# Phase-boundary overlap: early first source transpose, late-step source transposes, and border sums ahead of the final row gathers

A Trainium2 kernel in raw Bass, reviewed for correctness before it was run.

## The reference

~~~python
import numpy as np
import jax
import jax.numpy as jnp
def _softmax(x, axis=-1):
    return jax.nn.softmax(x, axis=axis)
def _gelu(x):
    return jax.nn.gelu(x, approximate=True)
def _silu(x):
    return jax.nn.silu(x)
def _sigmoid(x):
    return jax.nn.sigmoid(x)
def _layernorm(x, axis=-1, eps=1e-05):
    m = jnp.mean(x, axis=axis, keepdims=True)
    v = jnp.var(x, axis=axis, keepdims=True)
    return (x - m) / jnp.sqrt(v + eps)
def _scatter_add(tgt, idx, src, axis=0):
    return tgt.at[idx].add(src)
def _segment_sum(src, seg, n):
    return jax.ops.segment_sum(src, seg, n)
kernel_name = 'mk_gnn_resnorm_d2_gnn_r8_7613c3'
def setup_inputs(seed: int=0):
    np.random.seed(seed)
    _w = jnp.asarray
    def _rec_inputs():
        import jax
        import jax.numpy as jnp
        _gk = jax.random.key(seed)
        x = -0.0009044 + 1 * jax.random.normal(jax.random.fold_in(_gk, 1), (12500, 32), jnp.float32)
        _s = jax.random.randint(jax.random.fold_in(_gk, 2), (100000,), 0, 12500, jnp.int32)
        _d = jax.random.randint(jax.random.fold_in(_gk, 3), (100000,), 0, 12500, jnp.int32)
        _loop = jnp.arange(12500, dtype=jnp.int32)
        src = jnp.concatenate([_s, _d, _loop])
        dst = jnp.concatenate([_d, _s, _loop])
        _o = jnp.argsort(dst, stable=True)
        src = src[_o]
        dst = dst[_o]
        edge_attr_32 = 0.000196303 + 1.00016 * jax.random.normal(jax.random.fold_in(_gk, 12), (212500, 32), jnp.float32)
        edge_type_86 = jax.random.randint(jax.random.fold_in(_gk, 14), (212500,), 0, 86, jnp.int32)
        return (x, src, dst, edge_attr_32, edge_type_86)
    x, src, dst, edge_attr_32, edge_type_86 = _rec_inputs()
    def _L0_gnn_setup():
        import jax, jax.numpy as jnp
        import numpy as np
        N_NODES = 6250
        N_EDGES = 100000
        X_DIM = 32
        E_DIM = 32
        HID = 64
        OUT = 32
        key = jax.random.key(seed)
        ks = jax.random.split(key, 6)
        x = jax.random.normal(ks[0], (N_NODES, X_DIM), dtype=jnp.float32)
        edge_index = jax.random.randint(ks[1], (2, N_EDGES), 0, N_NODES, dtype=jnp.int64)
        edge_attr = jax.random.normal(ks[2], (N_EDGES, E_DIM), dtype=jnp.float32)
        in_dim = 2 * X_DIM + E_DIM
        W1 = jax.random.normal(ks[3], (in_dim, HID), dtype=jnp.float32) * (1.0 / np.sqrt(in_dim))
        b1 = jnp.zeros((HID,), dtype=jnp.float32)
        W2 = jax.random.normal(ks[4], (HID, OUT), dtype=jnp.float32) * (1.0 / np.sqrt(HID))
        b2 = jnp.zeros((OUT,), dtype=jnp.float32)
        return {'x': x, 'edge_index': edge_index, 'edge_attr': edge_attr, 'W1': W1, 'b1': b1, 'W2': W2, 'b2': b2}
    _L0_gnn_all = _L0_gnn_setup()
    _L0_gnn_in = {k: v for k, v in _L0_gnn_all.items() if k in ('W1', 'b1', 'W2', 'b2')}
    del _L0_gnn_all
    def _L1_gnn_setup():
        import jax, jax.numpy as jnp
        import numpy as np
        N_NODES = 6250
        N_EDGES = 100000
        INP_DIM = 32
        OUT_DIM = 32
        ATTN_DIM = 32
        NUM_RELS = 86
        NUM_BASES = 16
        GAMMA = 0.0
        key = jax.random.key(seed)
        ks = jax.random.split(key, 12)
        return {'h': jax.random.normal(ks[0], (N_NODES, INP_DIM), jnp.float32), 'weight': jax.random.normal(ks[1], (NUM_BASES, INP_DIM, OUT_DIM), jnp.float32), 'w_comp': jax.random.normal(ks[2], (NUM_RELS, NUM_BASES), jnp.float32), 'self_loop_weight': jax.random.normal(ks[3], (INP_DIM, OUT_DIM), jnp.float32), 'A1_w': jax.random.normal(ks[4], (ATTN_DIM, INP_DIM), jnp.float32), 'A1_b': jax.random.normal(ks[5], (ATTN_DIM,), jnp.float32), 'A2_w': jax.random.normal(ks[6], (ATTN_DIM, INP_DIM), jnp.float32), 'A2_b': jax.random.normal(ks[7], (ATTN_DIM,), jnp.float32), 'rel_emb': jax.random.normal(ks[8], (NUM_RELS, ATTN_DIM), jnp.float32), 'src': jax.random.randint(ks[9], (N_EDGES,), 0, N_NODES, jnp.int32), 'dst': jax.random.randint(ks[10], (N_EDGES,), 0, N_NODES, jnp.int32), 'etype': jax.random.randint(ks[11], (N_EDGES,), 0, NUM_RELS, jnp.int32)}
    _L1_gnn_all = _L1_gnn_setup()
    _L1_gnn_in = {k: v for k, v in _L1_gnn_all.items() if k in ('weight', 'w_comp', 'self_loop_weight', 'A1_w', 'A1_b', 'A2_w', 'A2_b', 'rel_emb')}
    del _L1_gnn_all
    return {'x': x, 'src': src, 'dst': dst, 'edge_attr_32': edge_attr_32, 'edge_type_86': edge_type_86, 'L0_gnn_W1': _L0_gnn_in['W1'], 'L0_gnn_b1': _L0_gnn_in['b1'], 'L0_gnn_W2': _L0_gnn_in['W2'], 'L0_gnn_b2': _L0_gnn_in['b2'], 'L1_gnn_weight': _L1_gnn_in['weight'], 'L1_gnn_w_comp': _L1_gnn_in['w_comp'], 'L1_gnn_self_loop_weight': _L1_gnn_in['self_loop_weight'], 'L1_gnn_A1_w': _L1_gnn_in['A1_w'], 'L1_gnn_A1_b': _L1_gnn_in['A1_b'], 'L1_gnn_A2_w': _L1_gnn_in['A2_w'], 'L1_gnn_A2_b': _L1_gnn_in['A2_b'], 'L1_gnn_rel_emb': _L1_gnn_in['rel_emb']}
def reference(x, src, dst, edge_attr_32, edge_type_86, L0_gnn_W1, L0_gnn_b1, L0_gnn_W2, L0_gnn_b2, L1_gnn_weight, L1_gnn_w_comp, L1_gnn_self_loop_weight, L1_gnn_A1_w, L1_gnn_A1_b, L1_gnn_A2_w, L1_gnn_A2_b, L1_gnn_rel_emb):
    import jax
    import jax.numpy as jnp
    def _L0_gnn_ref(x, edge_index, edge_attr, W1, b1, W2, b2):
        import jax, jax.numpy as jnp
        import numpy as np
        N_NODES = 6250
        N_EDGES = 100000
        X_DIM = 32
        E_DIM = 32
        HID = 64
        OUT = 32
        num_nodes = x.shape[0]
        rol, col = (edge_index[0], edge_index[1])
        e_feat = jnp.concatenate([x[rol], x[col], edge_attr], axis=-1)
        h = jax.nn.relu(e_feat @ W1 + b1)
        v = h @ W2 + b2
        x_cand = jax.ops.segment_max(v, col, num_segments=num_nodes)
        return jnp.maximum(x_cand, x[:, -v.shape[-1]:])
    def _L1_gnn_ref(h, weight, w_comp, self_loop_weight, A1_w, A1_b, A2_w, A2_b, rel_emb, src, dst, etype):
        import jax, jax.numpy as jnp
        import numpy as np
        N_NODES = 6250
        N_EDGES = 100000
        INP_DIM = 32
        OUT_DIM = 32
        ATTN_DIM = 32
        NUM_RELS = 86
        NUM_BASES = 16
        GAMMA = 0.0
        E = src.shape[0]
        N = h.shape[0]
        x = h[src]
        y = h[dst]
        c = w_comp[etype]
        xb = jnp.einsum('ei,bio->ebo', x, weight)
        msg = jnp.einsum('eb,ebo->eo', c, xb)
        x_hat = x @ A1_w.T + A1_b
        y_hat = y @ A2_w.T + A2_b + rel_emb[etype]
        scale = jnp.sqrt(jnp.asarray(INP_DIM, h.dtype))
        a = jnp.tanh(jax.nn.relu(jnp.sum(x_hat * y_hat, axis=-1) / scale))
        a = jnp.where(a > GAMMA, a, jnp.zeros_like(a))
        nei = jax.ops.segment_sum(a[:, None] * msg, dst, num_segments=N)
        last_e = jax.ops.segment_max(jnp.arange(E, dtype=jnp.int32), dst, num_segments=N)
        last_e = jnp.clip(last_e, 0, E - 1)
        curr = h[src[last_e]] @ self_loop_weight
        in_deg = jax.ops.segment_sum(jnp.ones((E,), h.dtype), dst, num_segments=N)
        h_new = jnp.where((in_deg > 0)[:, None], nei + curr, jnp.zeros_like(nei))
        return jax.nn.relu(h_new)
    edge_index = jnp.stack([src, dst])
    x = _layernorm(x + _L0_gnn_ref(x, edge_index, edge_attr_32, L0_gnn_W1, L0_gnn_b1, L0_gnn_W2, L0_gnn_b2), axis=-1)
    x = _layernorm(x + _L1_gnn_ref(x, L1_gnn_weight, L1_gnn_w_comp, L1_gnn_self_loop_weight, L1_gnn_A1_w, L1_gnn_A1_b, L1_gnn_A2_w, L1_gnn_A2_b, L1_gnn_rel_emb, src, dst, edge_type_86), axis=-1)
    return x
_drawn_inputs = setup_inputs
def setup_inputs(seed=0):
    import zlib
    import numpy as np
    out = dict(_drawn_inputs(seed))
    spreads = {'L0_gnn_b1': (0.0, 0.1), 'L0_gnn_b2': (0.0, 0.1)}
    factors = {}
    for name, (base, spread) in spreads.items():
        noise = np.random.default_rng([zlib.crc32(name.encode()), seed]).standard_normal(out[name].shape)
        drawn = base * np.exp(spread * noise) if base else spread * noise
        out[name] = jnp.asarray(drawn.astype(out[name].dtype))
    for name, factor in factors.items():
        out[name] = (out[name] * factor).astype(out[name].dtype)
    return out
~~~

## The kernel before

This version passed the check below.

Parts that the change does not touch are left out, as marked.

~~~python
from contextlib import ExitStack
import numpy as np
import concourse.bass as bass
from concourse import mybir
P = 128
N_NODES, N_EDGES = 12500, 212500
F = 32
HID = 64
BASES = 16
STREAMS = 4
LEN = 512
TILES = LEN // P
SLOTS = STREAMS * TILES
STEPS = -(-N_EDGES // (STREAMS * LEN))
STEPS += -STEPS % 8
STREAM = STEPS * LEN
EDGES = STREAMS * STREAM
ROW = EDGES // P
NODE_COLS = -(-N_NODES // P)
NODES = P * NODE_COLS
CHUNK = 14
CHUNKS = NODE_COLS // CHUNK
GROUPS = [(a, min(a + 4, CHUNK)) for a in range(0, CHUNK, 4)]
SHIFT = 16384
SEARCH = 11
SEARCHES = (NODE_COLS + 1) // SEARCH
EARLY_COLS = 5 * SEARCH - 1
HALVES = [(0, 1024), (1024, ROW)]
PARTS = 3
KCH = BASES // 4
BIG = 3.0e38
EPS = 1e-5
PRE = 8
C_BANK = [(2, 3, 6)[n % 3] for n in range(SLOTS - 1)] + [3]
C_FREE = [max(m for m in range(-SLOTS, n) if C_BANK[m % SLOTS] == C_BANK[n]) + 1 for n in range(SLOTS)]
G_BUFS = 8
IN_FLIGHT = 3
TURNS = ((5, 6, 8, 9), 11, 0)
LATE_TURNS = ((9, 11, 13, 14), 15, 2)
ZERO = 2 * ROW
N_ZERO = EDGES * F // (P * ZERO)
LATE = 2 * STREAMS * LEN + G_BUFS * LEN + 2 * STREAMS * LEN
LATE = max(LATE, ZERO + 3 * ROW + ROW + 1 + (NODE_COLS + 1) * P // 2)
fp32, bf16, i32 = mybir.dt.float32, mybir.dt.bfloat16, mybir.dt.int32
ALU = mybir.AluOpType
ACT = mybir.ActivationFunctionType
AX = mybir.AxisListType
def bc(ap, shape, axis):
    return ap.unsqueeze(axis).broadcast_to(shape)
class Step:
# ... lines 51 to 58 left out
    def earlier(self, n):
        return self.i * (self.unroll // n) + self.off // n
    def exists(self):
        return not self.known or 0 <= self.at < STEPS
def run_steps(eng, body, unroll):
# ... lines 64 to 70 left out
def build(nc, t):
    ctx = ExitStack()
    with ctx:
        def sb(name, shape, dt=fp32):
            return ctx.enter_context(nc.sbuf_tensor(name, shape, dt))
        def dram(name, shape, dt=fp32):
            return nc.dram_tensor(name, shape, dt, kind="Internal").ap()
        def sem(name):
            return ctx.enter_context(nc.semaphore(name))
# ... lines 80 to 183 left out
        psum = ctx.enter_context(nc.psum_tensor("psum", [P, 8, 512], fp32))
# ... lines 185 to 256 left out
        N_CONST = 16
        N_SEARCH = 8
        block = ctx.enter_context(nc.Block())
        def wait_count(eng, s, semaphore, count):
            if s.known and count <= 0:
                return
            eng.wait_ge(semaphore, count)
            if not s.known and eng in waits_passed:
                eng.sem_inc(waits_passed[eng], 1)
        def wait_in(eng, s, semaphores, each=16):
# ... lines 267 to 269 left out
        def wait_step(eng, s, semaphore, each=1, lag=0, more=0):
            wait_count(eng, s, semaphore, (s.at - lag + 1) * each + more)
        found = [psum[:, 4 * u:4 * u + 4, :].rearrange("p b n -> p (b n)")[:, 0:ROW] for u in range(2)]
        rows_found = [psum[:, 4 * u + 3, 256:256 + NODE_COLS + 1] for u in range(2)]
# ... lines 274 to 287 left out
        def border_rows(eng, table, n):
            ends = table[EDGES - STREAMS:EDGES, 0:F]
            eng.dma_start(border[:, :, :], ends.partition_broadcast(P)).then_inc(border_in[n], 16)
        @block.sync
        def _(sp):
            def index_load0(s):
                wait_out(sp, s, gathered[0], 16 * SLOTS)
                sp.dma_start(src_idx[:, s.slot(PRE), :], idx_v[s.at]).then_inc(idx_in[0][s.slot(PRE)], 16)
            for off in range(PRE):
                index_load0(Step(PRE, 0, off))
# ... lines 298 to 323 left out
            def keep_load(n, s):
                wait_step(sp, s, scanned[n], lag=4)
                for g in range(STREAMS):
                    sp.dma_start(keep[F * g:F * g + F, s.slot(4), :],
                                 keep_v[s.at][g].partition_broadcast(F)).then_inc(keep_in[n][s.slot(4)], 16)
            def loads0(s):
                index = s.plus(PRE - 2)
                if index.exists() and (not s.known or index.at >= PRE):
                    index_load0(index)
                wait_step(sp, s, s_turned[0], lag=2)
                sp.dma_start(sp_in[:, s.slot(2)], spread_v[s.at]).then_inc(spread_in[0][s.slot(2)], 16)
                wait_step(sp, s, hid_done, each=2, lag=2)
                sp.dma_start(ea[:, s.slot(2), :], ea_v[s.at]).then_inc(ea_in[s.slot(2)], 16)
                keep_load(0, s)
            run_steps(sp, loads0, PRE)
            for u in range(2):
                sp.wait_ge(stored[0][u], 16 * (STEPS // 2))
            border_rows(sp, max_rows, 0)
            for c in range(CHUNKS):
                cols = slice(c * CHUNK, (c + 1) * CHUNK)
                sp.wait_ge(node_ready, c + 1)
                for k in range(4):
                    sp.dma_start(h_nodes[:, cols, k, :], h[:, cols, :]).then_inc(h_out, 16)
                sp.wait_ge(y_ready, c + 1)
                sp.dma_start(y_nodes[:, cols, :], y[:, cols, :]).then_inc(y_out, 16)
            sp.wait_ge(ends_in, 32)
            sp.wait_ge(y_spread, 16 * NODE_COLS)
            sp.dma_start(spread_heads, rows4[:, :]).then_inc(ends_out, 16)
            sp.wait_ge(ends_out, 32)
            def loads1(s):
                wait_out(sp, s, gathered[1], 16 * SLOTS)
                sp.dma_start(src_idx[:, s.slot(2), :], idx_v[s.at]).then_inc(idx_in[1][s.slot(2)], 16)
                wait_step(sp, s, onehot_ready, lag=2)
                sp.dma_start(types[:, s.slot(2)], type_v[s.at].partition_broadcast(P)
                             ).then_inc(types_in[s.slot(2)], 16)
                wait_step(sp, s, s_turned[1], lag=2)
                sp.dma_start(sp_in[:, s.slot(2)], spread_v[s.at]).then_inc(spread_in[1][s.slot(2)], 16)
                keep_load(1, s)
            run_steps(sp, loads1, 4)
            for u in range(4):
                sp.wait_ge(stored[1][u], 16 * (STEPS // 4))
            border_rows(sp, sum_rows, 1)
            for c in range(CHUNKS):
                cols = slice(c * CHUNK, (c + 1) * CHUNK)
                sp.wait_ge(node_ready, CHUNKS + c + 1)
                sp.dma_start(out_full[:, cols, :], agg[0:full, cols, :]).then_inc(result_out, 16)
                got = min((c + 1) * CHUNK, tail) - c * CHUNK
                if got > 0:
                    cols = slice(c * CHUNK, c * CHUNK + got)
                    sp.dma_start(out_tail[:, cols, :], agg[full:full + 1, cols, :]).then_inc(result_out, 16)
            sp.wait_ge(result_out, 16 * (CHUNKS + -(-tail // CHUNK)))
        @block.gpsimd
        def _(pool):
# ... lines 377 to 390 left out
            def gathers0(s):
                wait_in(pool, s, idx_in[0])
                wait_step(pool, s, x_turned[0], lag=PRE)
                for k in range(SLOTS):
                    gather(xg0[:, s.slot(PRE), k, :], t["x_dram"], src_idx[:, s.slot(PRE), k:k + 1],
# ... lines 396 to 409 left out
            for u in range(2):
                pool.wait_ge(stored[0][u], 16 * (STEPS // 2))
            for c in range(CHUNKS):
                for k in range(c * CHUNK, (c + 1) * CHUNK):
                    gather(agg[:, k, :], max_rows, last_i[:, k:k + 1], rows_got[0][c])
            for c in range(CHUNKS):
                pool.wait_ge(y_ready, c + 1)
                for k in range(c * CHUNK, (c + 1) * CHUNK):
                    scatter(spread, place_i[:, k:k + 1], y[:, k, :], y_spread)
            pool.wait_ge(y_out, 16 * CHUNKS)
            gather(rows4[:, :], y_dram, heads4[:, :], ends_in)
            pool.wait_ge(h_out, 4 * 16 * CHUNKS)
            def gathers1(s):
                wait_in(pool, s, idx_in[1])
# ... lines 424 to 430 left out
            for u in range(4):
                pool.wait_ge(stored[1][u], 16 * (STEPS // 4))
            for c in range(CHUNKS):
                if c >= 2:
# ... lines 435 to 440 left out
        def _(act):
# ... lines 442 to 446 left out
            for k in range(1, NODE_COLS + 1, 2):
                for q, (a, b) in enumerate(HALVES):
                    act.wait_ge(fetched[1], 2 * (k // 2) + q + 1)
                    if k > 1:
                        act.wait_ge(act_counted, 2 * (k // 2) + q - 1)
                    act.activation(counted[:, 1, a:b], found[1][:, a:b], ACT.Sign, bias=node_half[:, k:k + 1],
                                   scale=-1.0, accum_out=inside[:, q, k:k + 1]).then_inc(act_counted, 1)
            act.wait_ge(loaded, 16 * N_CONST)
            def store(n, s, tile, view):
                wait_step(act, s, o_ready[n])
                act.dma_start(view[s.at], tile).then_inc(stored[n][s.slot(len(stored[n]))], 16)
            def step0(s):
                u = s.slot(2)
                wait_step(act, s, x_turned[0])
# ... lines 461 to 472 left out
            def layer_norm(n):
                act.wait_ge(centred, n + 1)
                act.activation(node_c[:, :, :], node_b[:, :, :], ACT.Square).then_inc(squared, 1)
                act.wait_ge(var_ready, n + 1)
                act.activation(stat_b[:, :], stat_a[:, :], ACT.Sqrt, bias=eps[:, 0:1],
# ... lines 478 to 531 left out
            for c in range(CHUNKS):
                act.wait_ge(rows_got[1][c], 16 * CHUNK)
                if c > 0:
                    act.wait_ge(turned, CHUNKS + c)
                act.copy(y[:, 0:CHUNK, :], last_rows[:, c % 2, :, F:2 * F]).then_inc(picked, 1)
                turned_copy(CHUNKS + c)
                layer_norm(CHUNKS + c)
        @block.vector
        def _(dve):
# ... lines 541 to 556 left out
            def count(k):
                for q, (a, b) in enumerate(HALVES):
                    dve.wait_ge(fetched[0], 2 * (k // 2) + q + 1)
                    if k > 0:
                        dve.wait_ge(dve_counted, 2 * (k // 2) + q - 1)
                    dve.tensor_scalar(counted[:, 0, a:b], found[0][:, a:b], node_less[:, k:k + 1], None,
                                      ALU.is_lt, ALU.add, accum_out=inside[:, q, k:k + 1]
                                      ).then_inc(dve_counted, 1)
            def table_row(edge, out, a, b):
                link(dve.tensor_scalar(out, edge, float(STREAMS), None, ALU.mult))
# ... lines 567 to 570 left out
            def place_nodes(a, b):
                lo = a + 1 if a > 0 else 0
                for semaphore in (dve_counted, fetched[0]):
                    dve.wait_ge(semaphore, 2 * ((b + 2) // 2))
                for semaphore in (act_counted, fetched[1]):
                    dve.wait_ge(semaphore, 2 * ((b + 1) // 2))
                even, odd = (slice(lo + (u - lo) % 2, b + 1, 2) for u in range(2))
# ... lines 578 to 582 left out
                link(dve.tensor_scalar(inside[:, 0, odd], inside[:, 0, odd], 0.5, 0.5 * ROW, ALU.mult, ALU.add))
                dve.wait_ge(rows_read, 2 if a == 0 else 4)
                link(dve.scalar_tensor_tensor(first[:, new], rows_below[:, new], float(ROW), inside[:, 0, new],
                                              ALU.mult, ALU.add))
# ... lines 587 to 595 left out
            for c in range(SEARCHES):
                cols = slice(c * SEARCH, (c + 1) * SEARCH)
                dve.tensor_tensor(below[:, cols, :], bc(step_98[:, :], [P, SEARCH, P], 1),
                                  bc(head_col[:, cols], [P, SEARCH, P], 2), ALU.is_gt).then_inc(below_ready, 1)
                if c == 1:
                    dve.wait_ge(edges_in, 32)
# ... lines 602 to 616 left out
            link(dve.tensor_copy(last_i[:, :], place[:, :]))
            link(dve.tensor_scalar(no_edge[:, :], has[:, :], -1.0, BIG, ALU.add, ALU.mult))
            for g in range(1, STREAMS):
                link(dve.tensor_scalar(crosses2[:, g, :], begin, float(g * STREAM), None, ALU.is_lt))
                link(dve.tensor_scalar(crosses[:, g, :], last[:, :], float(g * STREAM), None, ALU.is_ge))
                link(dve.tensor_tensor(crosses[:, g, :], crosses[:, g, :], crosses2[:, g, :], ALU.mult))
                link(dve.tensor_scalar(no_cross[:, g, :], crosses[:, g, :], -1.0, BIG, ALU.add, ALU.mult))
            dve.wait_ge(loaded, 16 * N_CONST)
            link(dve.tensor_copy(rel_parts[:, 0, :], rel[:, :]))
# ... lines 626 to 629 left out
            for q in range(PARTS):
                link(dve.tensor_copy(comp_lhs[:, q * BASES:(q + 1) * BASES], rel_parts[:, q, F:F + BASES]))
            dve.tensor_copy(sel[:, :, :], sel_f[:, :, :]).then_inc(parted, 1)
            def before(s, tile, start=0.0):
                u = s.slot(2)
                return start if s.known and s.at == 0 else tile[:, 1 - u, LEN - 1:LEN]
            def spread_scan(n, s, b):
                wait_in(dve, s, keep_in[n], 16 * STREAMS)
                wait_step(dve, s, s_turned[n])
                wait_step(dve, s, d_ready[n], lag=1)
                dve.tensor_tensor_scan(dt_[:, s.slot(2), :], keep[:, s.slot(4), :], bank[b][:, :],
                                       before(s, dt_), ALU.mult, ALU.add).then_inc(d_ready[n], 1)
            def step0(s):
                u = s.slot(2)
                wait_step(dve, s, hid_done, each=2, lag=2)
                spread_scan(0, s, 1)
                wait_step(dve, s, scanned[0], lag=2)
                dve.tensor_scalar(fresh[:, u, :], keep[:, s.slot(4), :], -1.0, BIG, ALU.add, ALU.mult
                                  ).then_inc(fresh_ready, 1)
                wait_step(dve, s, v_done)
# ... lines 650 to 652 left out
                dve.tensor_tensor_scan(scan[:, u, :], fresh[:, u, :], bank[4][:, :], before(s, scan, -BIG),
                                       ALU.add, ALU.max).then_inc(scanned[0], 1)
            run_steps(dve, step0, PRE)
            shape = [P, CHUNK, F]
            def layer_norm(n, out):
                link(dve.tensor_reduce(stat_a[:, :], node_a[:, :, :], AX.X, ALU.add))
                link(dve.tensor_scalar(stat_c[:, :], stat_a[:, :], 1.0 / F, None, ALU.mult))
                dve.tensor_tensor(node_b[:, :, :], node_a[:, :, :], bc(stat_c[:, :], shape, 2), ALU.subtract
                                  ).then_inc(centred, 1)
                dve.wait_ge(centred, n + 1)
                dve.wait_ge(squared, n + 1)
                dve.tensor_reduce(stat_a[:, :], node_c[:, :, :], AX.X, ALU.add).then_inc(var_ready, 1)
                dve.wait_ge(dev_ready, n + 1)
                link(dve.reciprocal(stat_c[:, :], stat_b[:, :]))
                dve.tensor_tensor(out, node_b[:, :, :], bc(stat_c[:, :], shape, 2), ALU.mult
                                  ).then_inc(node_ready, 1)
                dve.wait_ge(node_ready, n + 1)
            dve.wait_ge(border_in[0], 16)
            for c in range(CHUNKS):
                cols = slice(c * CHUNK, (c + 1) * CHUNK)
                dve.wait_ge(rows_got[0][c], 16 * CHUNK)
                v = agg[:, cols, :]
                for g in range(1, STREAMS):
                    link(dve.tensor_tensor(node_b[:, :, :], bc(border[:, g - 1, :], shape, 1),
                                           bc(no_cross[:, g, cols], shape, 2), ALU.add))
                    link(dve.tensor_tensor(v, v, node_b[:, :, :], ALU.max))
                link(dve.tensor_tensor(v, v, bc(b2[:, :], shape, 1), ALU.add))
                link(dve.tensor_tensor(v, v, bc(no_edge[:, cols], shape, 2), ALU.add))
                link(dve.tensor_tensor(v, v, x[:, cols, :], ALU.max))
                link(dve.tensor_tensor(node_a[:, :, :], v, x[:, cols, :], ALU.add))
                layer_norm(c, h[:, cols, :])
                dve.wait_ge(mapped, c + 1)
                dve.tensor_tensor(y[:, cols, :], bank[7][:, 0:CHUNK * F].rearrange("p (t f) -> p t f", f=F),
                                  bc(a2b[:, :], shape, 1), ALU.add).then_inc(y_ready, 1)
            def one_hot(s):
                wait_in(dve, s, types_in)
# ... lines 689 to 691 left out
            def find_query(s):
                wait_step(dve, s, d_ready[1])
                wait_step(dve, s, rel_done)
                wait_step(dve, s, score_ready, lag=1)
                dve.tensor_tensor(query, dt_[:, s.slot(2), :], bank[5][:, :], ALU.add).then_inc(query_ready, 1)
            def find_score(s):
                wait_step(dve, s, query_ready)
                wait_step(dve, s, key_done)
                wait_step(dve, s, sum_done, lag=1)
                dve.scalar_tensor_tensor(score, bank[0][:, :], a1b[:, 0:1], query, ALU.add, ALU.mult
                                         ).then_inc(score_ready, 1)
            def product(s, n):
                k, g = divmod(n, STREAMS)
                wait_step(dve, s, coef_done, each=SLOTS, more=n - SLOTS + 1)
                wait_step(dve, s, x_ready[1], each=STREAMS, more=g - 3)
                wait_step(dve, s, msg_done, each=KCH, more=k - 3 - G_BUFS // STREAMS)
                dve.tensor_tensor(prod[:, n % G_BUFS, :], x4[:, s.slot(2), g, :],
                                  bank[C_BANK[n]][:, :], ALU.mult).then_inc(prod_ready, 1)
            def weigh(s):
                wait_step(dve, s, msg_done, each=KCH)
                wait_step(dve, s, weight_ready)
                wait_step(dve, s, scanned[1], lag=1)
                dve.scalar_tensor_tensor(wmsg, weight[:, s.slot(2), :], 0.0, bank[7][:, :], ALU.max, ALU.mult
                                         ).then_inc(wmsg_ready, 1)
            def sum_scan(s):
                wait_step(dve, s, wmsg_ready)
                wait_step(dve, s, o_turned[1], lag=2)
                dve.tensor_tensor_scan(scan[:, s.slot(2), :], keep[:, s.slot(4), :], wmsg, before(s, scan),
                                       ALU.mult, ALU.add).then_inc(scanned[1], 1)
            def step1(s):
                for n in range(SLOTS):
                    product(s, n)
                    if n == 3 and s.plus(-1).exists():
                        weigh(s.plus(-1))
                    if n == 4 and s.plus(-1).exists():
                        sum_scan(s.plus(-1))
                    if n == 5 and s.plus(2).exists():
                        one_hot(s.plus(2))
                    if n == 7 and s.plus(1).exists():
                        spread_scan(1, s.plus(1), 4)
                    if n == 8 and s.plus(1).exists():
                        find_query(s.plus(1))
                    if n == (15 if s.known and s.at == STEPS - 2 else 13) and s.plus(1).exists():
                        find_score(s.plus(1))
            first_step = Step(4, 0, 0)
            one_hot(first_step)
            one_hot(first_step.plus(1))
            spread_scan(1, first_step, 4)
            find_query(first_step)
            find_score(first_step)
            run_steps(dve, step1, 4)
            weigh(Step(4, 0, STEPS - 1))
            sum_scan(Step(4, 0, STEPS - 1))
            dve.wait_ge(border_in[1], 16)
            for c in range(CHUNKS):
                cols = slice(c * CHUNK, (c + 1) * CHUNK)
                dve.wait_ge(rows_got[1][c], 16 * CHUNK)
                v = agg[:, cols, :]
                nei = last_rows[:, c % 2, :, 0:F]
                for g in range(1, STREAMS):
                    link(dve.tensor_tensor(node_b[:, :, :], bc(border[:, g - 1, :], shape, 1),
                                           bc(crosses[:, g, cols], shape, 2), ALU.mult))
                    link(dve.tensor_tensor(v, nei if g == 1 else v, node_b[:, :, :], ALU.add))
                dve.wait_ge(mapped, CHUNKS + c + 1)
                dve.tensor_tensor(node_a[:, :, :], v, bank[7][:, 0:CHUNK * F].rearrange("p (t f) -> p t f", f=F),
                                  ALU.add).then_inc(added, 1)
                dve.wait_ge(added, c + 1)
                link(dve.tensor_tensor(node_b[:, :, :], node_a[:, :, :], bc(has[:, cols], shape, 2), ALU.mult))
                link(dve.scalar_tensor_tensor(node_a[:, :, :], node_b[:, :, :], 0.0, h[:, cols, :],
                                              ALU.max, ALU.add))
                layer_norm(CHUNKS + c, v)
        @block.tensor
        def _(pe):
            pe.wait_ge(lifted, 2)
            for k in range(NODE_COLS + 1):
                u = k % 2
                if k == EARLY_COLS + 1:
                    pe.wait_ge(rows_read, 2)
                if k % SEARCH == 0:
                    pe.wait_ge(below_ready, k // SEARCH + 1)
                for q, half in enumerate(HALVES):
                    if k >= 2:
                        pe.wait_ge((dve_counted, act_counted)[u], 2 * (k // 2) + q - 1)
                    for a in range(*half, 512):
                        b = min(a + 512, ROW)
                        for c in range(2):
                            last_ = pe.matmul(found[u][:, a:b], below[:, k, :], lift_parts[:, c, a:b],
                                              start=c == 0, stop=c == 1)
                    if q == 1:
                        last_ = pe.matmul(rows_found[u][:, k:k + 1], below[:, k, :],
                                          lift_parts[:, 0, ROW:ROW + 1], start=True, stop=True)
                    last_.then_inc(fetched[u], 1)
            pe.wait_ge(loaded, 16 * N_CONST)
            pe.wait_ge(parted, 1)
            def spread_turn(n, s, b):
                wait_in(pe, s, spread_in[n])
                out = bank[b][:, :].rearrange("p (n j) -> p j n", j=TILES)
                for j in range(TILES):
                    last_ = pe.transpose(out[:, j, :], sp_in[:, s.slot(2), j * STREAMS:(j + 1) * STREAMS, :],
                                         ident[:, :])
                last_.then_inc(s_turned[n], 1)
            def scan_turn(n, s, b):
                wait_step(pe, s, scanned[n])
                wait_step(pe, s, o_ready[n], lag=1)
                src = scan[:, s.slot(2), :].rearrange("p (n j) -> p j n", j=TILES)
                for j in range(TILES):
                    last_ = pe.transpose(bank[b][:, P * j:P * j + P], src[:, j, :], ident[:, :])
                last_.then_inc(o_turned[n], 1)
            def step0(s):
                u = s.slot(2)
                wait_in(pe, s, gathered[0], 16 * SLOTS)
                wait_step(pe, s, x_ready[0], lag=1)
                out = bank[0][:, :].rearrange("p (n j) -> p j n", j=TILES)
                for j in range(TILES):
                    last_ = pe.transpose(out[:, j, :], xg0[:, s.slot(PRE), j * STREAMS:(j + 1) * STREAMS, :],
                                         ident[:, :])
                last_.then_inc(x_turned[0], 1)
                wait_step(pe, s, d_ready[0], lag=1)
                spread_turn(0, s, 1)
                wait_step(pe, s, x_ready[0])
                wait_in(pe, s, ea_in)
                for q in range(2):
                    wait_step(pe, s, relu_done, each=2, lag=1, more=q - 1)
                    for k, rhs in enumerate((xt, ea, dt_)):
                        if rhs is dt_:
                            wait_step(pe, s, d_ready[0])
                        last_ = pe.matmul(bank[2 + q][:, :], w1[:, (0, 2, 1)[k], q, :], rhs[:, u, :],
                                          start=k == 0, stop=k == 2)
                    last_.then_inc(hid_done, 1)
                wait_step(pe, s, scanned[0], lag=1)
                for q in range(2):
                    wait_step(pe, s, relu_done, each=2, more=q - 1)
                    last_ = pe.matmul(bank[4][:, :], w2[:, q, :], hid[:, u, q, :], start=q == 0, stop=q == 1)
                last_.then_inc(v_done, 1)
                scan_turn(0, s, 5)
            run_steps(pe, step0, PRE)
            def node_map(n, source, weights):
                if n > 0:
                    pe.wait_ge(turned_sb, n)
                for k, (a, b) in enumerate(GROUPS):
                    m = F * (b - a)
                    last_ = pe.transpose(bank[6][0:m, P * k:P * k + P], source[:, a:b, :], ident[:, :])
                last_.then_inc(turned, 1)
                pe.wait_ge(turned_sb, n + 1)
                for k, (a, b) in enumerate(GROUPS):
                    m = F * (b - a)
                    last_ = pe.matmul(bank[7][:, F * a:F * b], node_t[0:m, P * k:P * k + P],
                                      weights[0:m, 0:m], start=True, stop=True)
                last_.then_inc(mapped, 1)
            for c in range(CHUNKS):
                pe.wait_ge(node_ready, c + 1)
                if c > 0:
                    pe.wait_ge(y_ready, c)
                node_map(c, h[:, c * CHUNK:(c + 1) * CHUNK, :], a2w)
            def coef(s, n):
                k, g = divmod(n, STREAMS)
                wait_step(pe, s, prod_ready, each=SLOTS, lag=1, more=C_FREE[n])
                pe.matmul(bank[C_BANK[n]][:, :], sel[:, (g % 2) * KCH + k, :], comp[:, s.slot(2), g // 2, :],
                          start=True, stop=True).then_inc(coef_done, 1)
            def messages(s, k):
                wait_step(pe, s, prod_ready, each=SLOTS, more=(k + 1) * STREAMS - SLOTS)
                if k == 0:
                    wait_step(pe, s, wmsg_ready, lag=1)
                for g in range(STREAMS):
                    last_ = pe.matmul(bank[7][F * g:F * g + F, :], basis[:, k, :],
                                      prod[:, (k * STREAMS + g) % G_BUFS, :], start=k == 0, stop=k == KCH - 1,
                                      tile_position=(0, F * g))
                last_.then_inc(msg_done, 1)
            def score_sum(s):
                wait_step(pe, s, score_ready)
                pe.matmul(bank[1][:, :], ones_blk[:, :], score, start=True, stop=True).then_inc(sum_done, 1)
            def compose(s):
                wait_step(pe, s, onehot_ready)
                wait_step(pe, s, score_ready, lag=1)
                wait_step(pe, s, weight_ready, lag=1)
                for g in range(STREAMS):
                    o = 64 * (g % 2)
                    last_ = pe.matmul(bank[g // 2][o:o + 64, :], comp_lhs[:, :], onehot[:, s.slot(2), g, :],
                                      start=True, stop=True, tile_position=(0, o))
                last_.then_inc(comp_done, 1)
            def relate(s):
                wait_step(pe, s, onehot_ready)
                wait_step(pe, s, query_ready, lag=1)
                for q in range(PARTS):
                    for g in range(STREAMS):
                        last_ = pe.matmul(bank[5][F * g:F * g + F, :], rel_parts[:, q, 0:F],
                                          onehot[:, s.slot(2), g, :], start=q == 0, stop=q == PARTS - 1,
                                          tile_position=(0, F * g))
                last_.then_inc(rel_done, 1)
            def source_turn(s, g):
                if g == 0:
                    wait_in(pe, s, gathered[1], 16 * SLOTS)
                if g < 2:
                    wait_step(pe, s, comp_ready, each=2, more=g - 1)
                else:
                    wait_step(pe, s, x_ready[1], each=STREAMS, more=g - 2 - 3)
                out = bank[g % 2][:, :].rearrange("p (n j) -> p j n", j=TILES)
                for j in range(TILES):
                    last_ = pe.transpose(out[:, j, :], xg[:, s.slot(2), j * STREAMS + g, :], ident[:, :])
                last_.then_inc(x_turned[1], 1)
            def find_key(s):
                wait_step(pe, s, x_ready[1], each=STREAMS)
                for g in range(STREAMS):
                    last_ = pe.matmul(bank[0][F * g:F * g + F, :], a1w[:, :], x4[:, s.slot(2), g, :],
                                      start=True, stop=True, tile_position=(0, F * g))
                last_.then_inc(key_done, 1)
            def step1(s):
                ahead, behind = s.plus(1), s.plus(-1)
                turns, key, summed = LATE_TURNS if s.known and s.at >= STEPS - 2 else TURNS
                for n in range(SLOTS):
                    coef(s, n)
                    if n == summed:
                        score_sum(s)
                    if n == 1 and behind.exists():
                        messages(behind, KCH - 1)
                    if n in (7, 10, 14):
                        messages(s, (n - 7 + 1) // 3)
                    if n == 12 and behind.exists():
                        scan_turn(1, behind, 4)
                    if ahead.exists():
                        if n == 2:
                            relate(ahead)
                        if n == 3:
                            compose(ahead)
                        if n == 4:
                            wait_step(pe, s, o_ready[1], lag=2)
                            spread_turn(1, ahead, 4)
                        if n in turns:
                            source_turn(ahead, turns.index(n))
                        if n == key:
                            find_key(ahead)
            first_step = Step(4, 0, 0)
            relate(first_step)
            compose(first_step)
            spread_turn(1, first_step, 4)
            for g in range(STREAMS):
                source_turn(first_step, g)
            find_key(first_step)
            run_steps(pe, step1, 4)
            messages(Step(4, 0, STEPS - 1), KCH - 1)
            scan_turn(1, Step(4, 0, STEPS - 1), 4)
            for c in range(CHUNKS):
                pe.wait_ge(picked, c + 1)
                if c > 0:
                    pe.wait_ge(added, c)
                node_map(CHUNKS + c, y[:, 0:CHUNK, :], self_w)
def _blocks(a, n):
    r, c = a.shape
    out = np.zeros((n * r, n * c), a.dtype)
    for i in range(n):
        out[i * r:(i + 1) * r, i * c:(i + 1) * c] = a
    return out
def kernel(x, src, dst, edge_attr_32, edge_type_86, L0_gnn_W1, L0_gnn_b1, L0_gnn_W2, L0_gnn_b2,
           L1_gnn_weight, L1_gnn_w_comp, L1_gnn_self_loop_weight, L1_gnn_A1_w, L1_gnn_A1_b,
           L1_gnn_A2_w, L1_gnn_A2_b, L1_gnn_rel_emb):
    from concourse import bacc
    from concourse.bass_utils import run_bass_kernel_spmd
    f32 = np.float32
    xs, src, dst, types, attr = (np.asarray(a) for a in (x, src, dst, edge_type_86, edge_attr_32))
    pad = EDGES - N_EDGES
    x_pad = np.concatenate([xs, np.zeros((NODES - N_NODES, F), f32)])
    src_pad = np.concatenate([src, np.zeros(pad, src.dtype)])
    dst_pad = np.concatenate([dst, np.full(pad, NODES, dst.dtype)])
    type_pad = np.concatenate([types, np.zeros(pad, types.dtype)])
    attr_pad = np.concatenate([attr, np.zeros((pad, F), f32)])
    prev = np.concatenate([np.full(1, -1, dst.dtype), dst_pad[:-1]])
    W1 = np.asarray(L0_gnn_W1).reshape(3, F, HID)
    w1 = np.zeros((P, 3, 2, P), f32)
    w2 = np.zeros((P, 2, P), f32)
    for g in range(STREAMS):
        q, o = g // 2, HID * (g % 2)
        w1[F * g:F * g + F, :, q, o:o + HID] = W1.transpose(1, 0, 2)
        w2[o:o + HID, q, F * g:F * g + F] = np.asarray(L0_gnn_W2)
    sel = np.zeros((2, 64, 2, KCH, 4, F), f32)
# ... lines 966 to 970 left out
    rel = np.zeros((P, F + BASES), f32)
    n_types = np.asarray(L1_gnn_rel_emb).shape[0]
    rel[:n_types, :F] = np.asarray(L1_gnn_rel_emb)
    rel[:n_types, F:] = np.asarray(L1_gnn_w_comp)
    nodes = (np.arange(P)[:, None] * NODE_COLS + np.arange(NODE_COLS + 1)[None, :]).astype(f32)
    arrays = {
        "x_dram": x_pad,
        "x_nodes": x_pad.reshape(P, NODE_COLS, F),
        "src_t": src_pad.reshape(STREAMS, STEPS, P, TILES).transpose(1, 2, 3, 0).reshape(STEPS, P, SLOTS),
        "dst_rows": dst_pad.reshape(P, ROW),
        "prev_rows": prev.reshape(P, ROW),
# ... lines 982 to 984 left out
        "step_98": np.tile(nodes[:, 0], (P, 1)),
        "minus_col": np.tile(-np.arange(NODE_COLS + 1, dtype=f32), (P, 1)),
# ... lines 987 to 990 left out
        "b1": np.tile(np.asarray(L0_gnn_b1), 2).reshape(P, 1),
        "b2": np.asarray(L0_gnn_b2),
        "a1w": np.concatenate([np.asarray(L1_gnn_A1_w).T, np.zeros((P - F, F), f32)]),
        "a1b": np.tile(np.asarray(L1_gnn_A1_b), 4).reshape(P, 1),
# ... lines 995 to 1009 left out
    t = {k: nc.dram_tensor("in_" + k, a.shape, mybir.dt.from_np(a.dtype), kind="ExternalInput").ap()
         for k, a in arrays.items()}
    t["out"] = nc.dram_tensor("out", (N_NODES, F), fp32, kind="ExternalOutput").ap()
# ... lines 1013 to 1016 left out
~~~

## The change

The change shortens waits where phases of the kernel meet. PE transposes the first gathered source tile of layer 0 before DVE has finished node placement and weight splitting, so the `parted` wait moves behind it and waits on the search counters free the PSUM banks. In the last steps of layer 1, the source transposes and the key matmul run after all sixteen coefficient matmuls. In the final node phase, the stream-border contributions of every chunk are summed into `agg` while the row gathers are in flight, leaving one add per chunk once its rows arrive.

~~~diff
--- before.py
+++ after.py
@@ -744,15 +744,21 @@
             sum_scan(Step(4, 0, STEPS - 1))
             dve.wait_ge(border_in[1], 16)
             for c in range(CHUNKS):
                 cols = slice(c * CHUNK, (c + 1) * CHUNK)
-                dve.wait_ge(rows_got[1][c], 16 * CHUNK)
+                v = agg[:, cols, :]
+                for g in range(1, STREAMS):
+                    lent = v if g == 1 else node_b[:, :, :]
+                    link(dve.tensor_tensor(lent, bc(border[:, g - 1, :], shape, 1),
+                                           bc(crosses[:, g, cols], shape, 2), ALU.mult))
+                    if g > 1:
+                        link(dve.tensor_tensor(v, v, lent, ALU.add))
+            for c in range(CHUNKS):
+                cols = slice(c * CHUNK, (c + 1) * CHUNK)
                 v = agg[:, cols, :]
                 nei = last_rows[:, c % 2, :, 0:F]
-                for g in range(1, STREAMS):
-                    link(dve.tensor_tensor(node_b[:, :, :], bc(border[:, g - 1, :], shape, 1),
-                                           bc(crosses[:, g, cols], shape, 2), ALU.mult))
-                    link(dve.tensor_tensor(v, nei if g == 1 else v, node_b[:, :, :], ALU.add))
+                dve.wait_ge(rows_got[1][c], 16 * CHUNK)
+                link(dve.tensor_tensor(v, nei, v, ALU.add))
                 dve.wait_ge(mapped, CHUNKS + c + 1)
                 dve.tensor_tensor(node_a[:, :, :], v, bank[7][:, 0:CHUNK * F].rearrange("p (t f) -> p t f", f=F),
                                   ALU.add).then_inc(added, 1)
                 dve.wait_ge(added, c + 1)
@@ -781,9 +787,8 @@
                         last_ = pe.matmul(rows_found[u][:, k:k + 1], below[:, k, :],
                                           lift_parts[:, 0, ROW:ROW + 1], start=True, stop=True)
                     last_.then_inc(fetched[u], 1)
             pe.wait_ge(loaded, 16 * N_CONST)
-            pe.wait_ge(parted, 1)
             def spread_turn(n, s, b):
                 wait_in(pe, s, spread_in[n])
                 out = bank[b][:, :].rearrange("p (n j) -> p j n", j=TILES)
                 for j in range(TILES):
@@ -796,17 +801,20 @@
                 src = scan[:, s.slot(2), :].rearrange("p (n j) -> p j n", j=TILES)
                 for j in range(TILES):
                     last_ = pe.transpose(bank[b][:, P * j:P * j + P], src[:, j, :], ident[:, :])
                 last_.then_inc(o_turned[n], 1)
-            def step0(s):
-                u = s.slot(2)
+            def first_turn(s):
                 wait_in(pe, s, gathered[0], 16 * SLOTS)
                 wait_step(pe, s, x_ready[0], lag=1)
                 out = bank[0][:, :].rearrange("p (n j) -> p j n", j=TILES)
                 for j in range(TILES):
                     last_ = pe.transpose(out[:, j, :], xg0[:, s.slot(PRE), j * STREAMS:(j + 1) * STREAMS, :],
                                          ident[:, :])
                 last_.then_inc(x_turned[0], 1)
+            def step0(s):
+                u = s.slot(2)
+                if not s.known or s.at > 0:
+                    first_turn(s)
                 wait_step(pe, s, d_ready[0], lag=1)
                 spread_turn(0, s, 1)
                 wait_step(pe, s, x_ready[0])
                 wait_in(pe, s, ea_in)
@@ -823,8 +831,12 @@
                     wait_step(pe, s, relu_done, each=2, more=q - 1)
                     last_ = pe.matmul(bank[4][:, :], w2[:, q, :], hid[:, u, q, :], start=q == 0, stop=q == 1)
                 last_.then_inc(v_done, 1)
                 scan_turn(0, s, 5)
+            for counted_ in (dve_counted, act_counted):
+                pe.wait_ge(counted_, 2 * (NODE_COLS // 2))
+            first_turn(Step(PRE, 0, 0))
+            pe.wait_ge(parted, 1)
             run_steps(pe, step0, PRE)
             def node_map(n, source, weights):
                 if n > 0:
                     pe.wait_ge(turned_sb, n)
@@ -896,9 +908,10 @@
                                       start=True, stop=True, tile_position=(0, F * g))
                 last_.then_inc(key_done, 1)
             def step1(s):
                 ahead, behind = s.plus(1), s.plus(-1)
-                turns, key, summed = LATE_TURNS if s.known and s.at >= STEPS - 2 else TURNS
+                late_step = s.known and s.at >= STEPS - 2
+                turns, key, summed = LATE_TURNS if late_step else TURNS
                 for n in range(SLOTS):
                     coef(s, n)
                     if n == summed:
                         score_sum(s)
@@ -915,12 +928,16 @@
                             compose(ahead)
                         if n == 4:
                             wait_step(pe, s, o_ready[1], lag=2)
                             spread_turn(1, ahead, 4)
-                        if n in turns:
+                        if n in turns and not late_step:
                             source_turn(ahead, turns.index(n))
-                        if n == key:
+                        if n == key and not late_step:
                             find_key(ahead)
+                if late_step and ahead.exists():
+                    for g in range(STREAMS):
+                        source_turn(ahead, g)
+                    find_key(ahead)
             first_step = Step(4, 0, 0)
             relate(first_step)
             compose(first_step)
             spread_turn(1, first_step, 4)
~~~

## The check

The check is the build for the chip, then a run in the instruction-level simulator with its race detector on. The run must end, and the outputs must be finite and agree with the reference within bounds. The ways it can end:

A. it passes
B. a data race: two accesses to the same memory (SBUF, PSUM or DRAM) that nothing orders, a PSUM bank conflict among them
C. a semaphore race: a wait that different increments can meet, or an increment or clear that is not ordered with a wait and can change what the wait sees
D. deadlock or hang: instructions wait on each other for ever, whether the build finds the cycle, the simulator stops, or the run times out
E. NaN or inf turns up in an output or on the way
F. wrong values: finite, but they differ from the reference by more than the check allows
G. a read of memory that was never written or still holds another tile's data, or an access out of bounds
H. the build refuses the kernel: no space, an operand or instruction that the hardware rules do not allow, or a check of the builder such as low-precision accumulation
I. the chip stops the program with an error

## The review, before the run

**Early `first_turn`: PSUM bank 0.** This place deserves the least trust. The search phase uses `found = [psum[:, 4 * u:4 * u + 4, :]...[:, 0:ROW]]`. `STEPS` is 104, `EDGES` is 212992 and `ROW` is 1664. So `found[0]` covers banks 0 to 2 and part of bank 3, and `found[1]` covers banks 4 to 7. `first_turn` transposes into all of `bank[0]`, taken here as PSUM bank 0 (its definition is not shown), which `found[0]` owns during the search.

The old order came from `pe.wait_ge(parted, 1)`. DVE raises `parted` in program order after `place_nodes`, hence after all counting. The new order before `first_turn` is `pe.wait_ge(counted_, 2 * (NODE_COLS // 2))` for both counters.

- `NODE_COLS` is 98, so both waits ask for 98.
- PE searches `range(NODE_COLS + 1)`, which is k = 0 to 98, or 99 columns.
- ACT takes odd k, 1 to 97: 49 columns of two halves, 98 increments. Its wait is complete.
- DVE takes even k, 0 to 98: 50 columns, 100 increments. `place_nodes` confirms this, because with b = 98 it waits for `2 * ((b + 2) // 2)` = 100.

The DVE wait therefore stops after k = 96. It adds nothing, since PE already waited for `2 * (k // 2) + q - 1` = 98 before the second half of k = 98. `count(98)` with q = 0 reads `found[0][:, 0:1024]`, banks 0 and 1, and signals 99. Nothing makes PE wait for 99.

Other possible orders:

- `loaded` concerns the constant loads.
- The `x_ready[0]` wait with lag 1 is skipped at step 0.
- `gathered[0]` comes from the `PRE`-deep source prefetch, which appears independent of the search. The Pool lines between are hidden; a scatter of placed rows ahead of these gathers would restore the order, but prefetching suggests otherwise.

The timing is also tight. DVE begins the 1024-column half when the first half of k = 98 is fetched and needs over 1 µs. PE has only two 512-column and two 128-column matmuls plus a one-column one left. The result is an unordered PE write against a DVE read of bank 0. The Trainium skill's PSUM page calls same-bank, same-quadrant access by two engines a collision.

**Rest of `first_turn`.** `ident` is covered by `loaded`. Step 0 is known, so `if not s.known or s.at > 0` neither repeats nor skips a turn, and `x_turned[0]` still rises once per step. ACT may now copy into `xt` before `parted`; this is safe unless `xt` shares search storage, which is not shown. `spread_turn` and the `w1` matmuls remain behind `parted`.

**Late step of layer 1.** Only s = `STEPS - 2` has an `ahead`. All four turns and `find_key` now follow `coef(s, 15)`. DVE runs `find_score(ahead)` after `product(s, 15)`, which needs only `coef_done`, so no cycle appears. `coef(15)` reuses bank 3 and needs product 13, which is earlier on DVE. `compose(ahead)` waits for `score_ready` and `weight_ready` of s; the turns wait for `comp_ready` or `x_ready[1]`. Banks 0 and 1 stay ordered. ACT's hidden order leaves a small deadlock risk.

**Border sums.** `border_in[1]` follows every `stored[1]`, so the main loop is over. Under that name, `agg` was last touched in layer 0 by linked DVE operations; whether it shares storage is not shown. `node_b` was last read by ACT's Square, covered by `squared`. Each step is linked. All of v is written before `v = nei + v`, and output DMAs still wait for `node_ready`. `added` still follows the read of `last_rows`. The link count per chunk stays 6.

**Numerics.** Only the association of the sums changes, in fp32, which is harmless.

Chances: A 9%, B 82%, C 2%, D 3%, E 0.5%, F 1.5%, G 1%, H 0.5%, I 0.5%.

Forecast: B

## The result

The version failed with a data race.

~~~text
PsumBankConflict: PSUM bank conflict (core 0): PE WRITE(psum) and the earlier DVE READ(psum) both use PSUM bank 0, partitions 0-31, and nothing orders them: the earlier instruction is DVE instruction #136 and engine PE is only synchronized with DVE instructions through #135. Two engines may not access one 2048-byte PSUM bank within the same 32-partition quadrant at the same time, reads included and whether or not their bytes overlap (here partitions 0-127 on DVE and 0-127 on PE): the bank is one single-ported RAM per partition and the hardware does not arbitrate. On trn2 the NEFF runs to completion and NRT reports TRAINIUM_NC_ERROR_TYPE_PSUM_COLLISION (NRT_EXEC_COMPLETED_WITH_ERR, code 1004), a colliding read can return corrupted data and a colliding Activation or DVE write is mostly dropped; measured for every pairing of a PE write, an Activation read or write and a DVE read or write in one block, clean across quadrants and across banks. Order the two with a semaphore wait, or put them on different banks. (neuron-cc's scheduler fences such pairs, in a pass concourse does not run; Tile serializes the accesses to each PSUM bank.)
Prior Instruction I-18117 : DVE TensorScalarPtr wait:S[dve_counted]>=97 out=[dt.bfloat16@late_set+25986:[[32642, 128], [1, 1024]], dt.float32@inside_set+98:[[198, 128], [1, 1]]] in=[dt.float32@psum_set:[[4096, 128], [1, 1024]], dt.float32@node_less_set+98:[[99, 128], [1, 1]]] op0=AluOpType.is_lt reverse0=False op1=AluOpType.add reverse1=False apply_transpose=False is_tensor_scalar_addr=False is_scalar_tensor_tensor=False is_tensor_tensor_scan=False negate_second_output=False  update:S[dve_counted]++1
Current Instruction I-21375 :  PE Matmult wait:S[gathered0_0]>=256 out=[dt.float32@psum_set:[[4096, 128], [4, 128]]] in=[dt.float32@ident_set:[[128, 128], [1, 128]], dt.float32@xg_set:[[4096, 128], [1, 128]]] start_tensor_calc=True stop_tensor_calc=True is_transpose=True tile_size=(128, 128) tile_position=(0, 0) 
~~~

## The repair

A later version passed the same check. Against the failing version:

~~~diff
--- before.py
+++ after.py
@@ -826,20 +826,19 @@
                         last_ = pe.matmul(bank[2 + q][:, :], w1[:, (0, 2, 1)[k], q, :], rhs[:, u, :],
                                           start=k == 0, stop=k == 2)
                     last_.then_inc(hid_done, 1)
                 wait_step(pe, s, scanned[0], lag=1)
                 for q in range(2):
                     wait_step(pe, s, relu_done, each=2, more=q - 1)
                     last_ = pe.matmul(bank[4][:, :], w2[:, q, :], hid[:, u, q, :], start=q == 0, stop=q == 1)
                 last_.then_inc(v_done, 1)
                 scan_turn(0, s, 5)
-            for counted_ in (dve_counted, act_counted):
-                pe.wait_ge(counted_, 2 * (NODE_COLS // 2))
+            pe.wait_ge(dve_counted, 2 * (NODE_COLS // 2 + 1))
             first_turn(Step(PRE, 0, 0))
             pe.wait_ge(parted, 1)
             run_steps(pe, step0, PRE)
             def node_map(n, source, weights):
                 if n > 0:
                     pe.wait_ge(turned_sb, n)
                 for k, (a, b) in enumerate(GROUPS):
                     m = F * (b - a)
                     last_ = pe.transpose(bank[6][0:m, P * k:P * k + P], source[:, a:b, :], ident[:, :])
~~~

## Why

**The lines at fault.** The new code before layer 0 is:

`for counted_ in (dve_counted, act_counted):`
`    pe.wait_ge(counted_, 2 * (NODE_COLS // 2))`
`first_turn(Step(PRE, 0, 0))`

It uses one count for two semaphores that end at different values. The search runs over `range(NODE_COLS + 1)`, which is k = 0 to 98, or 99 columns. ACT counts the odd ones, 1 to 97: 49 columns, 98 increments. DVE counts the even ones, 0 to 98: 50 columns, 100 increments. The wait asks for 98 of both.

**How the message comes about.** The prior instruction waits for `S[dve_counted]>=97` and uses `node_less_set+98` and `inside_set+98`. That is `count(98)` with q = 0, because 2 * (98 // 2) + 0 - 1 = 97. It reads 1024 columns from the start of `psum_set`, which are PSUM banks 0 and 1, and its own increment is the 99th.

The current instruction is a PE matmul with `is_transpose=True`, waiting for `S[gathered0_0]>=256`. That is `16 * SLOTS` with 16 slots. Its output starts at offset 0 of `psum_set` with a step of 4, so it is the j = 0 transpose of `first_turn`, writing bank 0.

PE had already waited for 98 before issuing the second half of column 98, so the new DVE wait added no order at all. With 98, PE knows only that both halves of column 96 are done. The message agrees: PE is synchronized through DVE #135, and the reader is #136.

**What ordered it before.** `pe.wait_ge(parted, 1)` stood before every layer-0 transpose. DVE raises `parted` after `place_nodes`, which for b = 98 waits for `2 * ((b + 2) // 2)`, or 100. Moving that wait behind `first_turn` removed the order.

**The repair.** `pe.wait_ge(dve_counted, 2 * (NODE_COLS // 2 + 1))` asks for 100, DVE's final count. Both halves of column 98 have then been read before PE writes bank 0. This is a real order between the two instructions, so it cures the race and does not merely silence the check. For bank 0 alone, 99 would be enough by the count, since the second half starts at column 1024, in bank 2; not run.

Dropping the `act_counted` wait has nothing to do with the cure. ACT reads `found[1]`, banks 4 to 7, while `first_turn` writes only bank 0. Everything later on PE still follows `parted`, and DVE reaches that only after `place_nodes` has waited for ACT's counts.

The late-step order in layer 1 and the early border sums are untouched by the repair, and the repaired version passes with both in place.

**Not settled.** The run does not show whether the two accesses overlapped in simulated time, what value the read would have returned, or how much time the early turn saves.

## On a chip

Yes, it could do harm, if the source gathers land early enough for the transpose to meet the last count. The Trainium skill's page "PSUM — Partial Sum Buffer" says that two engines on one bank and quadrant at the same time are not arbitrated, raise a collision error with status 1004, and can return wrong data to the reader. By the code, a transpose that wrote bank 0 first would also replace the search data that `count(98)` still has to read; how often the two would meet on a chip is not shown.

## The review in hindsight

The review was right, and by the cause it named. The deciding step was to count each engine's columns separately: "DVE takes even k, 0 to 98: 50 columns, 100 increments", against a wait for 98. It checked that total against the `place_nodes` wait. It then showed that PE had already waited for 98, so the new line added nothing, and named `count(98)` with q = 0 on bank 0. The tool reports that same pair.

It took `bank[0]` to be PSUM bank 0 and said so; the message confirms it.

Two side remarks are inexact. `product(s, 15)` is described with "which needs only `coef_done`", but it also waits for `x_ready[1]` and `msg_done`; `find_key(s)` awaited that `x_ready[1]` count earlier, and that `msg_done` count comes from `messages(s, 1)`, ahead of the late turns, so neither makes a cycle. The other is "`node_b` was last read by ACT's Square". In `layer_norm`, DVE's final multiply reads `node_b` after the Square, followed by `dve.wait_ge(node_ready, n + 1)`. The conclusion that the reuse is safe still holds.

## What to carry to other kernels

When work is moved ahead of a wait, list every access which that wait was ordering and check the replacement against each of them, the last on each engine included. Where columns or trips are dealt out in turn to two engines, each raising its own semaphore by the same amount per trip, and their number is odd, the two semaphores end at different totals, so work out each final count separately. A wait whose count the engine has already passed adds no order. In PSUM, compare by bank and quadrant, reads included.
